# A change to a kernel

A Trainium2 kernel in raw Bass. Each change is traced through the code before it is run; then its result is given, and at the end why.

## The inputs

The reference program's inputs, by name, type and shape:

~~~text
L0_attn_x: float32 [8, 512, 128]
L0_attn_wq: float32 [128, 128]
L0_attn_bq: float32 [128]
L0_attn_wk: float32 [128, 128]
L0_attn_bk: float32 [128]
L0_attn_wv: float32 [128, 128]
L0_attn_bv: float32 [128]
L0_attn_wp: float32 [128, 128]
L0_attn_bp: float32 [128]
L0_ffn_weight: float32 [128, 128]
L0_ffn_bias: float32 [128]
~~~

## The kernel

This version passes the check below. Parts that the changes do not touch are left out, as marked.

~~~python
from contextlib import ExitStack
import numpy as np
import concourse.bass as bass
from concourse import mybir
F32 = mybir.dt.float32
F32R = mybir.dt.float32r
BF16 = mybir.dt.bfloat16
U32 = mybir.dt.uint32
ALU = mybir.AluOpType
ACT = mybir.ActivationFunctionType
X = mybir.AxisListType.X
P = 128
# ... lines 13 to 16 left out
N_HEAD = 16
# ... lines 18 to 21 left out
def build_layer(nc, x, proj_wT, ffn_w, bias_cols, bias_rows, tables, out):
    B, T, C = x.shape
    H, D = N_HEAD, C // N_HEAD
    NT = T // P
    NP = H // 2
    NG = H // 4
    SLOTS = 10
    NB = C // BLOCK
    VW = 32
    assert C == P and D == 8 and NT == 4 and NG == 4 and B % 2 == 0
    q_dram = nc.dram_tensor("q_parts", (2, P, T), F32).ap()
    k_dram = nc.dram_tensor("k_parts", (2, P, T), F32).ap()
    with ExitStack() as ctx:
# ... lines 35 to 38 left out
        def sem(name):
            return ctx.enter_context(nc.semaphore(name))
# ... lines 41 to 47 left out
        WQ, WQS, WK, WKS, WV, WO = range(6)
# ... lines 49 to 56 left out
        xT = sb("xT", [P, T])
        rot_a = sb("rot_a", [P, 2, T])
        rot_b = sb("rot_b", [P, 2, T])
        part_hi = sb("part_hi", [P, 2, T], F32R)
        qs = [sb(f"qs{i}", [P, NP, T], F32R) for i in range(2)]
        ks = [sb(f"ks{i}", [P, NP, 2, T], F32R) for i in range(2)]
        val = [sb(f"val{i}", [P, NT, H, VW]) for i in range(2)]
        negmax = sb("negmax", [P, 2, 2, 2, NT])
        maxrow = sb("maxrow", [16, 2, P], F32R)
        prob = [sb(f"prob{i}", [P, SLOTS, T]) for i in range(2)]
        y_raw = sb("y_raw", [P, 2, T])
        rden = sb("rden", [P, NT, 4])
        y_tok = sb("y_tok", [P, NT, H, D])
# ... lines 70 to 87 left out
        exp_ps = [ps(f"exp_ps{i}", [P, T]) for i in range(2)]
        val_ps = ps("val_ps", [P, T])
        misc = ps("misc", [P, T])
        const_in = sem("const_in")
        fw_in = sem("fw_in")
        x_loaded = sem("x_loaded")
        res_loaded = sem("res_loaded")
        parts_out = sem("parts_out")
        q_stacked = sem("q_stacked")
        k_stacked = sem("k_stacked")
        maxrow_in = sem("maxrow_in")
        stored = sem("stored")
        cleared_k = sem("cleared_k")
        cleared = sem("cleared")
        ones_set = sem("ones_set")
# ... lines 103 to 108 left out
        lo_done = sem("lo_done")
        max_full = sem("max_full")
        max_done = sem("max_done")
        exp_full = sem("exp_full")
# ... lines 113 to 140 left out
        nmr2_done = sem("nmr2_done")
        x2_done = sem("x2_done")
        block = ctx.enter_context(nc.Block())
        x_tiles = x.rearrange("b (i p) c -> b p i c", p=P)
        out_tiles = out.rearrange("b (i p) c -> b p i c", p=P)
# ... lines 146 to 176 stand in the diff
        def load_x(sp, f, use=None):
            if use is not None:
# ... lines 179 to 200 stand in the diff
                    part = r // 2 if which == 0 else r % 2
                    src = dram[part, 64 * s:64 * s + 64, :].rearrange("(p d) t -> d p t", d=D)
                    if which == 0:
                        sp.dma_start(qs[par][rows, :, :].bitcast(F32), src).then_inc(q_stacked, 16)
                    else:
                        sp.dma_start(ks[par][rows, :, s, :].bitcast(F32), src).then_inc(k_stacked, 16)
                if which == 0:
                    m = 64 * s + 32
                    sp.dma_start(qs[par][m:m + 1, :, :].bitcast(F32),
                                 ks[par][m + 8:m + 9, :, s, :].bitcast(F32)).then_inc(q_stacked, 16)
        def store(sp, b):
            sp.wait_ge(x2_done, b + 1)
            sp.dma_start(out_tiles[b], x2[:, :, :]).then_inc(stored, 16)
        @block.sync
        def _(sp):
            load_x(sp, 0)
            sp.dma_start(tab[:, :], tables).then_inc(const_in, 16)
            sp.dma_start(wT[:, :, :], proj_wT).then_inc(const_in, 16)
            sp.dma_start(bcol[:, :], bias_cols).then_inc(const_in, 16)
# ... lines 220 to 244 stand in the diff
        @block.tensor
        def _(pe):
            def transposes(use, src, width=P):
                pe.wait_ge(misc_free, use)
# ... lines 249 to 252 left out
            def turn_x(f, use):
                pe.wait_ge(x_loaded, 16 * (f + 1))
                pe.wait_ge(misc_free, use) if not (isinstance(use, int) and use == 0) else None
                for i in range(NT):
                    last = nc.tensor.transpose(misc[:, i * P:(i + 1) * P], x_in[:, i, :], ident)
                    if i == NT - 2:
                        pass
                last.then_inc(misc_full, 1)
            def project_front(use, w):
                pe.wait_ge(misc_free, use)
                nc.tensor.matmul(misc[:, :], wT[:, w, :], xT[:, :], start=True, stop=True).then_inc(misc_full, 1)
            def project_values(f, use):
                pe.wait_ge(misc_free, use)
                for i in range(NT):
                    last = nc.tensor.matmul(misc[:, i * P:(i + 1) * P], xT[:, i * P:(i + 1) * P],
                                            wT[:, WV, :], start=True, stop=True)
                last.then_inc(misc_full, 1)
            def score_unit(b, g, u, par):
                n = 5 * NG * b + 5 * g + u
# ... lines 272 to 278 stand in the diff
                bank = max_ps[u % 2] if g % 2 == 0 else max_ps[1 - u % 2]
                for j in range(2):
                    if u < 2:
                        parts = [(2 * u + j, 3, 0)]
# ... lines 283 to 286 left out
                    for c, i, at in parts:
                        p, s = head(g, c)
                        width = (i + 1) * P
                        nc.tensor.matmul(bank[:, j, at:at + width], qs[par][:, p, i * P:width],
                                         ks[par][:, p, s, 0:width], start=True, stop=False,
                                         skip_group_check=True)
                        last = nc.tensor.matmul(bank[:, j, at + width - P:at + width], ident_bf[:, :],
                                                causal_bf[:, :], start=False, stop=True,
                                                skip_group_check=True)
                last.then_inc(max_full, 1)
            def softmax_bank(b, g, k, par):
# ... lines 298 to 304 stand in the diff
                elif k < 8:
                    parts = [(k - 4, 3, 0), (k - 4, 1, P)]
                else:
                    parts = [(2 * (k - 8), 2, 0), (2 * (k - 8) + 1, 2, 2 * P)]
                for c, j, at in parts:
                    p, s = head(g, c)
                    last = nc.tensor.matmul(exp_ps[k % 2][:, at:at + T - j * P],
                                            ks[par][:, p, s, j * P:(j + 1) * P],
                                            qs[par][:, p, j * P:T], start=True, stop=True)
# ... lines 314 to 320 stand in the diff
                    if j == 0:
                        pr = prob[g % 2][:, c, :]
                    elif j == 1:
                        pr = prob[g % 2][:, 4 + c, P:T]
# ... lines 325 to 328 left out
                    last = nc.tensor.matmul(val_ps[32 * c:32 * c + VW, j * P:T],
                                            val[par][:, j, 4 * g + c, :], pr, start=j == 0, stop=j == 2,
# ... lines 331 to 333 left out
            def turn_max(b, g, use):
                pe.wait_ge(max_done, 5 * (NG * b + g + 1))
# ... lines 336 to 338 left out
            def turn_y(b, g, use):
                pe.wait_ge(y_copied, NG * b + g + 1)
# ... lines 341 to 363 left out
            pe.wait_ge(const_in, 16 * N_CONST)
            turn_x(0, 0)
            project_front(1, WQ)
            project_front(2, WQS)
# ... lines 368 to 373 stand in the diff
                score_unit(0, 0, u, 0)
# ... lines 375 to 383 stand in the diff
                        if k % 2 == 0:
                            if g < 2:
                                score_unit(b, g + 2, k // 2, par)
                            elif not last:
                                score_unit(b + 1, g - 2, k // 2, 1 - par)
                        if k in (0, 2, 4, 6) and not (first and g == 0):
                            j = (0, 1, 3, 2)[k // 2]
                            if g == 0:
# ... lines 392 to 420 stand in the diff
                            if (g, k) == (1, 2):
                                project_out(misc_at(g, k))
                            if (g, k) == (3, 1):
                                turn_xd(b - 1, misc_at(g, k))
                            if (g, k) == (3, 4):
# ... lines 426 to 436 stand in the diff
            turn_y_back(B - 1, TAIL["y_back"])
            project_out(TAIL["project"])
            turn_xd(B - 1, TAIL["xd"])
            linear(B - 1, TAIL["linear"])
        @block.scalar
        def _(act):
            def copy_misc(use, dst, src=None):
                act.wait_ge(misc_full, use + 1)
                nc.scalar.activation(dst, misc[:, :] if src is None else src, ACT.Copy).then_inc(misc_free, 1)
            def copy_xT(f, use):
                act.wait_ge(misc_full, use + 1)
# ... lines 448 to 460 stand in the diff
                act.wait_ge(misc_free, use + 1)
                for s in range(2):
                    act.dma_start(qs_now[0][64 * s + 32:64 * s + 33, 2 * g:2 * g + 2, :].bitcast(F32),
                                  maxrow[8 * s:8 * s + 8, g % 2, :].bitcast(F32)).then_inc(maxrow_in, 16)
            qs_now = [None]
# ... lines 466 to 472 stand in the diff
            def copy_y(b, g):
                n = NG * b + g
                act.wait_ge(val_full, n + 1)
                nc.scalar.activation(y_raw[:, g % 2, :], val_ps[:, :], ACT.Copy).then_inc(y_copied, 1)
            def norm(b, which, dst, src, ready, done):
                act.wait_ge(ready, b + 1)
                for i in range(NT):
                    last = nc.scalar.activation(dst[:, i, :], src[:, i, :], ACT.Identity,
# ... lines 481 to 497 stand in the diff
                            else:
                                max_rows(b + 1, 0, misc_at(g, k))
                        if k == 7 and not (first and g == 0):
                            if g == 0:
# ... lines 502 to 514 stand in the diff
                            if (g, k) == (1, 7):
                                norm(b - 1, 0, x1, x1, nmr1_done, x1_done)
# ... lines 517 to 532 stand in the diff
            copy_misc(TAIL["xd"], backT[:, :])
            act.wait_ge(stored, 16 * (B - 1))
            norm(B - 1, 1, x2, x2, nmr2_done, x2_done)
        @block.vector
        def _(dve):
# ... lines 538 to 544 stand in the diff
                V.scalar_tensor_tensor(dst, misc[:, :], bcol[:, w:w + 1], sin if sine else cos,
                                       ALU.add, ALU.mult).then_inc(misc_free, 1)
            def set_values(f, use, par):
                dve.wait_ge(misc_full, use + 1)
                if isinstance(f, int) and f < 2:
                    dve.wait_ge(cleared, 7)
                else:
                    dve.wait_ge(val_full, NG * (f - 1))
                bias = brow[:, 0, :].rearrange("p (a h d) -> p a h d", a=1, d=D).broadcast_to([P, NT, H, D])
                V.tensor_tensor(val[par][:, :, :, 0:D],
                                misc[:, :].rearrange("p (i h d) -> p i h d", i=NT, d=D), bias,
                                ALU.add).then_inc(misc_free, 1)
            def row_maxima(b, g, u):
                n = 5 * NG * b + 5 * g + u
# ... lines 559 to 572 left out
            def norm_y(b, g, use):
                dve.wait_ge(misc_full, use + 1)
                src = misc[:, :].rearrange("p (i c w) -> p i c w", i=NT, w=VW)
                V.reciprocal(rden[:, :, :], src[:, :, :, D]).then_inc(rden_set, 1)
                dve.wait_ge(rden_set, NG * b + g + 1)
                r = rden[:, :, :].rearrange("p i (c a) -> p i c a", a=1).broadcast_to([P, NT, 4, D])
                V.tensor_tensor(y_tok[:, :, 4 * g:4 * g + 4, :], src[:, :, :, 0:D], r, ALU.mult)\
# ... lines 580 to 585 left out
            def moments(b, use, which, h, st_done, mv_done):
                dve.wait_ge(misc_free, use + 1)
                for i in range(NT):
                    last = V.bn_stats(stats[:, which, i, :], h[:, i, :])
                last.then_inc(st_done, 1)
                ready = b + 1 if isinstance(b, int) else dve.snap(b + 1)
                dve.wait_ge(ones_set, 1)
                dve.wait_ge(st_done, ready)
                for i in range(NT):
                    last = V.bn_aggr(mv[:, which, i, :], stats[:, which, i, :])
                last.then_inc(mv_done, 1)
            def shift(b, which, rstd_done, done):
                dve.wait_ge(rstd_done, b + 1)
                V.scalar_tensor_tensor(nmr[:, which, :], mv[:, which, :, 0], -1.0, rstd[:, which, :],
# ... lines 600 to 621 left out
            def quantize_weights():
                amx, scl, inv = fw_s[:, 0, :], fw_s[:, 1, :], fw_s[:, 2, :]
                a, m, r, o = (fw_t[:, i, :, :] for i in range(4))
                def spread(v):
                    return v.rearrange("p (n a) -> p n a", a=1).broadcast_to([P, NB, BLOCK])
                def step(n, ins):
                    ins.then_inc(fw_step, 1)
                    dve.wait_ge(fw_step, n)
                step(1, V.tensor_reduce(amx, fw[:, :, :], X, ALU.max, apply_absolute_value=True))
                step(2, V.tensor_scalar(scl, amx, 1.0 / FP6_MAX, SCALE_FLOOR, ALU.mult, ALU.max))
                step(3, V.reciprocal(inv, scl))
                step(4, V.tensor_tensor(a, fw[:, :, :], spread(inv), ALU.mult))
                step(5, V.tensor_scalar(m.bitcast(U32), a.bitcast(U32), EXPONENT_BITS, None, ALU.bitwise_and))
                step(6, V.tensor_scalar(m, m, 1.0, None, ALU.max))
                step(7, V.scalar_tensor_tensor(r, m, MAGIC, a, ALU.mult, ALU.add))
                step(8, V.scalar_tensor_tensor(r, m, -MAGIC, r, ALU.mult, ALU.add))
                step(9, V.scalar_tensor_tensor(o, m, MAGIC_ODD, a, ALU.mult, ALU.add))
                step(10, V.scalar_tensor_tensor(o, m, -MAGIC_ODD, o, ALU.mult, ALU.add))
                step(11, V.tensor_tensor(o, o, r, ALU.min))
                step(12, V.tensor_tensor(o, o, spread(scl), ALU.mult))
            V.memset(ks[0][:, :, :, :].bitcast(F32), 0.0).then_inc(cleared_k, 1)
            dve.wait_ge(const_in, 16 * N_CONST)
            rotate_part(0, 1, 0, 0)
            rotate_part(0, 2, 0, 1)
            rotate_part(0, 3, 1, 0)
            rotate_part(0, 4, 1, 1)
            dve.wait_ge(cleared_k, 1)
            for s in range(2):
# ... lines 650 to 663 stand in the diff
                            if g < 2:
# ... lines 665 to 686 stand in the diff
                            if (g, k) == (1, 3):
                                moments(b - 1, misc_at(1, 2), 0, x1, st1_done, mv1_done)
                            if (g, k) == (1, 6):
                                shift(b - 1, 0, rstd1_done, nmr1_done)
                            if (g, k) == (1, 9):
                                block_scales(b - 1)
                            if (g, k) == (2, 3):
                                magic(b - 1)
                            if (g, k) == (2, 9):
                                lower(b - 1)
                            if (g, k) == (3, 4):
                                add_residual(b - 1, misc_at(g, k), x2, x1_bias, x1b_done)
                            if (g, k) == (3, 5):
# ... lines 700 to 710 stand in the diff
            shift(B - 1, 0, rstd1_done, nmr1_done)
            block_scales(B - 1)
            magic(B - 1)
# ... lines 714 to 718 left out
        def _(gp):
            G = nc.gpsimd
            ready_reg = gp.alloc_register("mask_ready")
            def rotate_sum(f, which, use):
                gp.wait_ge(misc_free, use + 1)
                G.tensor_tensor(rot_a[:, which, :], rot_a[:, which, :], rot_b[:, which, :], ALU.add)\
                    .then_inc(rotated, 1)
            def split_lo(f, which):
                gp.wait_ge(hi_done, 2 * f + 1 + which)
                G.tensor_tensor(rot_b[:, which, :], rot_a[:, which, :], part_hi[:, which, :].bitcast(F32),
                                ALU.subtract).then_inc(lo_done, 1)
            def mask(b, g, m):
                n = NG * SLOTS * b + SLOTS * g
                ready = n + 2 * m + 2
                if not isinstance(n, int):
                    gp.reg_mov(ready_reg, ready)
                    ready = gp.snap(ready_reg)
                gp.wait_ge(masks_cast, 2)
                gp.wait_ge(exp_done, ready)
                pr = prob[g % 2]
                if m < 2:
                    at, pattern = pr[:, 2 * m:2 * m + 2, 0:P], [[0, 2], [1, P]]
                elif m < 4:
                    at, pattern = pr[:, 2 * m:2 * m + 2, 0:2 * P], [[0, 2], [0, 2], [1, P]]
                else:
                    at = pr[:, 8:10, :].rearrange("p j (w c) -> p (j w) c", c=2 * P)[:, :, 0:P]
                    pattern = [[0, 4], [1, P]]
                G.affine_select(out=at, in_=at, compare_op=ALU.is_ge, fill=0.0, base=0, pattern=pattern,
# ... lines 747 to 753 stand in the diff
            def deviation(b, which, ready, mid, done):
                gp.wait_ge(ready, b + 1)
                G.tensor_tensor(vpe[:, which, :], mv[:, which, :, 1], eps4[:, :], ALU.add).then_inc(mid, 1)
                gp.wait_ge(mid, b + 1)
                G.tensor_tensor(rstd[:, which, :], vpe[:, which, :], half4[:, :], ALU.pow).then_inc(done, 1)
            def over_scales(b):
                gp.wait_ge(mxi_done, b + 1)
                inv = mxi[:, :].rearrange("p (n a) -> p n a", a=1).broadcast_to([P, NT * NB, BLOCK])
                G.tensor_tensor(xq[:, :, :], x1[:, :, :].rearrange("p i (n c) -> p (i n) c", c=BLOCK), inv,
# ... lines 763 to 769 stand in the diff
            def round_add(b, odd):
                gp.wait_ge(mag_done, b + 1)
                G.tensor_tensor(rnd[:, odd, :, :], xq[:, :, :], mag[:, odd, :, :], ALU.add).then_inc(add_done, 1)
            def round_sub(b, odd):
                gp.wait_ge(add_done, 2 * b + 1 + odd)
                G.tensor_tensor(rnd[:, odd, :, :], rnd[:, odd, :, :], mag[:, odd, :, :], ALU.subtract)\
                    .then_inc(rnd_done if odd else even_done, 1)
            def dequantize(b):
                gp.wait_ge(min_done, b + 1)
                s = mxs[:, :].rearrange("p (n a) -> p n a", a=1).broadcast_to([P, NT * NB, BLOCK])
                G.tensor_tensor(rnd[:, 1, :, :], rnd[:, 0, :, :], s, ALU.mult).then_inc(xd_done, 1)
            G.memset(qs[0][:, :, :].bitcast(F32), 0.0).then_inc(cleared, 1)
            G.memset(eps4[:, :], LN_EPS).then_inc(cleared, 1)
            G.memset(half4[:, :], -0.5).then_inc(cleared, 1)
            gp.wait_ge(const_in, 16 * N_CONST)
            G.tensor_copy(ident_bf[:, :], ident).then_inc(masks_cast, 1)
            G.tensor_copy(causal_bf[:, :], causal).then_inc(masks_cast, 1)
            rotate_sum(0, 0, 2)
# ... lines 788 to 793 stand in the diff
                last = G.memset(ks[1][64 * s + 32:64 * s + 33, :, s, :].bitcast(F32), 1.0)
            last.then_inc(cleared, 1)
            gp.wait_ge(cleared, 5)
            G.memset(qs[1][:, :, :].bitcast(F32), 0.0).then_inc(cleared, 1)
# ... lines 798 to 817 stand in the diff
                            if (g, k) == (1, 4):
                                deviation(b - 1, 0, mv1_done, vpe1_done, rstd1_done)
                            if (g, k) == (2, 0):
                                over_scales(b - 1)
                            if (g, k) == (2, 1):
                                bias_x1(b - 1)
                            if (g, k) == (2, 4):
                                round_add(b - 1, 0)
                            if (g, k) == (2, 5):
                                round_add(b - 1, 1)
                            if (g, k) == (2, 6):
                                round_sub(b - 1, 0)
                            if (g, k) == (2, 8):
                                round_sub(b - 1, 1)
                            if (g, k) == (3, 0):
# ... lines 833 to 843 stand in the diff
            bias_x1(B - 1)
            round_add(B - 1, 0)
            round_add(B - 1, 1)
# ... lines 847 to 850 left out
def constants(T, C):
    D = C // N_HEAD
    half = D // 2
    i = np.arange(half, dtype=np.float32)
    theta = (np.float32(1.0) / np.power(np.float32(10000.0), np.float32(2.0) * i / np.float32(D))).astype(np.float32)
    angle = np.arange(T, dtype=np.float32)[:, None] * theta[None, :]
    c, s = np.cos(angle).astype(np.float32), np.sin(angle).astype(np.float32)
    d = np.arange(C) % D
# ... lines 859 to 863 left out
def kernel(L0_attn_x, L0_attn_wq, L0_attn_bq, L0_attn_wk, L0_attn_bk, L0_attn_wv, L0_attn_bv, L0_attn_wp,
# ... lines 865 to 868 left out
    B, T, C = x.shape
    D = C // N_HEAD
    o = np.arange(C)
    order = ((o % 64) // D * 2 + o // 64) * D + o % D
# ... lines 873 to 875 left out
    proj = np.ascontiguousarray(np.stack(
        [wq[order].T, wq[swapped].T, wk[order].T, wk[swapped].T, wv.T, wp.T], axis=1))
    cols = np.ascontiguousarray(np.stack([bq[order], bq[swapped], bk[order], bk[swapped]], axis=1))
    rows = np.ascontiguousarray(np.broadcast_to(
        np.stack([np.asarray(L0_attn_bv), np.asarray(L0_attn_bp), np.asarray(L0_ffn_bias)])[None], (P, 3, C)))
# ... lines 881 to 889 left out
~~~

## The check

Each version is built for the chip and then run in the instruction-level simulator with its race detector on. The run must end, and the outputs must be finite and agree with the reference within bounds. A version can fail by a data race, a semaphore race, a deadlock, NaN or inf, wrong values, a read of memory that it has not written, or a refusal by the build. The simulator fills memory that was never written with NaN and refuses most reads of bytes that still belong to an earlier tile.

## Change 1, to the kernel above

~~~diff
--- before.py
+++ after.py
@@ -146,31 +146,34 @@
         EXP_SCALE = float(np.float32(1.0 / np.sqrt(D)))
         N_CONST = 5
         N_PARTS = 4
-        MISC = [((0, 0), "xT"), ((0, 1), "q"), ((0, 2), "max"), ((0, 3), "q_swap"), ((0, 4), "k"),
-                ((0, 5), "k_swap"), ((0, 7), "v"), ((0, 8), "y"),
+        MISC = [((0, 1), "max"), ((0, 7), "v"), ((0, 8), "y"),
                 ((1, 0), "y_back"), ((1, 1), "max"), ((1, 2), "project"), ((1, 9), "y"),
-                ((2, 1), "max"), ((2, 9), "y"),
+                ((2, 1), "max"), ((2, 2), "xT"), ((2, 4), "q"), ((2, 5), "q_swap"), ((2, 7), "k"),
+                ((2, 8), "k_swap"), ((2, 9), "y"),
                 ((3, 1), "xd"), ((3, 2), "max"), ((3, 4), "linear"), ((3, 9), "y")]
-        FRONT = ["xT", "q", "q_swap", "k", "k_swap", "v"]
+        FRONT = ["xT", "q", "q_swap", "k", "k_swap"]
         BACK = ["y_back", "project", "xd", "linear"]
-        N_BEFORE = len(FRONT) + 1
-        def misc_order(first, last):
+        N_BEFORE = 2 * len(FRONT) + 2
+        def misc_order(b):
+            first, last, ahead = is_at(b, 0), is_at(b, B - 1), not (is_at(b, B - 1) or is_at(b, B - 2))
             order = []
             for (g, k), what in MISC:
-                if last and (what in FRONT or (what == "max" and g == NG - 1)):
+                if what in FRONT and not ahead or last and (what == "v" or what == "max" and g == NG - 1):
                     continue
-                if first and (what in BACK or (what == "y" and g == 0)):
+                if first and (what in BACK or what == "y" and g == 0):
                     if what == "y_back":
                         order.append(((1, 0), "weights"))
                     continue
                 order.append(((g, k), what))
             return order
-        N_FIRST = len(misc_order(True, False))
-        N_EACH = len(MISC)
-        def misc_use(b, first, last, g, k):
-            at = [place for place, _ in misc_order(first, last)].index((g, k))
-            return N_BEFORE + at if first else N_BEFORE + N_FIRST + N_EACH * (b - 1) + at
-        N_ALL = N_BEFORE + N_FIRST + N_EACH * (B - 2) + len(misc_order(False, True))
+        def is_at(b, n):
+            return isinstance(b, int) and b == n
+        def misc_use(b, g, k):
+            at = [place for place, _ in misc_order(b)].index((g, k))
+            if isinstance(b, int):
+                return N_BEFORE + sum(len(misc_order(a)) for a in range(b)) + at
+            return N_BEFORE + len(misc_order(0)) + len(MISC) * (b - 1) + at
+        N_ALL = N_BEFORE + sum(len(misc_order(b)) for b in range(B))
         TAIL = {"y": N_ALL, "y_back": N_ALL + 1, "project": N_ALL + 2, "xd": N_ALL + 3, "linear": N_ALL + 4}
         def head(g, c):
             return 2 * g + c // 2, c % 2
@@ -179,22 +182,23 @@
                 sp.wait_ge(misc_full, use + 1)
             sp.dma_start(x_in[:, :, :], x_tiles[f]).then_inc(x_loaded, 16)
         def load_residual(sp, b):
-            if not (isinstance(b, int) and b == 0):
+            if not (is_at(b, 0)):
                 sp.wait_ge(mv1_done, b)
             sp.dma_start(x_res[:, :, :], x_tiles[b]).then_inc(res_loaded, 16)
-        def stack(sp, f, par, which):
+        def write_parts(sp, f, which):
             dram = (q_dram, k_dram)[which]
-            used = NG * SLOTS * (f - 1)
-            arrived = 16 * (N_PARTS * f + 2 * (which + 1))
             sp.wait_ge(lo_done, 2 * f + 1 + which)
             sp.dma_start(dram[0], part_hi[:, which, :].bitcast(F32)).then_inc(parts_out, 16)
             sp.dma_start(dram[1], rot_b[:, which, :]).then_inc(parts_out, 16)
-            if isinstance(f, int) and f < 2:
-                sp.wait_ge(cleared_k, 1)
-                sp.wait_ge(cleared, 3 if f == 0 else 6)
-            else:
-                sp.wait_ge(exp_full, used)
-            sp.wait_ge(parts_out, arrived)
+        def stack(sp, f, par, which):
+            dram = (q_dram, k_dram)[which]
+            if which == 0:
+                if isinstance(f, int) and f < 2:
+                    sp.wait_ge(cleared_k, 1)
+                    sp.wait_ge(cleared, 3 if f == 0 else 6)
+                else:
+                    sp.wait_ge(exp_full, NG * SLOTS * (f - 1))
+            sp.wait_ge(parts_out, 16 * (N_PARTS * f + 2 * (which + 1)))
             for s in range(2):
                 for r in range(4):
                     rows = slice(64 * s + 8 * r, 64 * s + 8 * r + 8)
@@ -220,25 +224,29 @@
             sp.dma_start(brow[:, :, :], bias_rows).then_inc(const_in, 16)
             sp.dma_start(fw[:, :, :], ffn_w.rearrange("o (n c) -> o n c", c=BLOCK)).then_inc(const_in, 16)
             load_x(sp, 1, 0)
-            stack(sp, 0, 0, 0)
-            stack(sp, 0, 0, 1)
-            def body(b, par, first=False, last=False, two_ahead=True):
-                if not last:
+            for which in range(2):
+                write_parts(sp, 0, which)
+                stack(sp, 0, 0, which)
+            write_parts(sp, 1, 0)
+            write_parts(sp, 1, 1)
+            def body(b, par):
+                if not is_at(b, B - 1):
                     stack(sp, b + 1, 1 - par, 0)
                     stack(sp, b + 1, 1 - par, 1)
-                if not first:
+                if not is_at(b, 0):
                     load_residual(sp, b - 1)
-                if two_ahead:
-                    load_x(sp, b + 2, misc_use(b, first, last, 0, 0))
-                if not first:
+                if not (is_at(b, B - 1) or is_at(b, B - 2)):
+                    load_x(sp, b + 2, misc_use(b, 0, 1) - 1)
+                    write_parts(sp, b + 2, 0)
+                    write_parts(sp, b + 2, 1)
+                if not is_at(b, 0):
                     store(sp, b - 1)
-            body(0, 0, first=True)
+            body(0, 0)
             with sp.Fori(1, B - 3, 2) as i:
                 body(i, 1)
                 body(i + 1, 0)
-            body(B - 3, 1, two_ahead=True)
-            body(B - 2, 0, two_ahead=False)
-            body(B - 1, 1, last=True, two_ahead=False)
+            for b in range(B - 3, B):
+                body(b, b % 2)
             load_residual(sp, B - 1)
             store(sp, B - 1)
             sp.wait_ge(stored, 16 * B)
@@ -272,7 +280,7 @@
                 if u == 0:
                     pe.wait_ge(q_stacked, 160 * (b + 1))
                     pe.wait_ge(k_stacked, 128 * (b + 1))
-                if isinstance(b, int) and b == 0 and g == 0 and u < 2:
+                if is_at(b, 0) and g == 0 and u < 2:
                     pass
                 else:
                     pe.wait_ge(max_done, n - 1)
@@ -298,7 +306,7 @@
                 n = NG * SLOTS * b + SLOTS * g + k
                 if k == 0:
                     pe.wait_ge(maxrow_in, 32 * (NG * b + g + 1))
-                if not (isinstance(b, int) and b == 0 and g == 0 and k < 2):
+                if not (is_at(b, 0) and g == 0 and k < 2):
                     pe.wait_ge(exp_done, n - 1)
                 if k < 4:
                     parts = [(k, 0, 0)]
@@ -314,7 +322,7 @@
                 last.then_inc(exp_full, 1)
             def value_part(b, g, j, par):
                 n = NG * b + g
-                if j == 0 and not (isinstance(b, int) and b == 0 and g == 0):
+                if j == 0 and not (is_at(b, 0) and g == 0):
                     pe.wait_ge(y_copied, n)
                 pe.wait_ge(masked, 5 * n + (2, 4, 5, 4)[j])
                 for c in range(4):
@@ -368,6 +376,11 @@
             project_front(3, WK)
             project_front(4, WKS)
             project_values(0, 5)
+            turn_x(1, 6)
+            project_front(7, WQ)
+            project_front(8, WQS)
+            project_front(9, WK)
+            project_front(10, WKS)
             pe.wait_ge(masks_cast, 2)
             pe.wait_ge(ones_set, 1)
             for u in range(5):
@@ -375,9 +388,10 @@
             turn_max(0, 0, N_BEFORE - 1)
             for u in range(5):
                 score_unit(0, 1, u, 0)
-            def body(b, par, first=False, last=False):
+            def body(b, par):
+                first, last, ahead = is_at(b, 0), is_at(b, B - 1), not (is_at(b, B - 1) or is_at(b, B - 2))
                 def misc_at(g, k):
-                    return misc_use(b, first, last, g, k)
+                    return misc_use(b, g, k)
                 for g in range(NG):
                     for k in range(SLOTS):
                         softmax_bank(b, g, k, par)
@@ -392,29 +406,29 @@
                                 value_part(b - 1, NG - 1, j, 1 - par)
                             else:
                                 value_part(b, g - 1, j, par)
-                        if ((g, k), "max") in misc_order(first, last):
+                        if ((g, k), "max") in misc_order(b):
                             if g < 3:
                                 turn_max(b, g + 1, misc_at(g, k))
                             else:
                                 turn_max(b + 1, 0, misc_at(g, k))
-                        if ((g, k), "y") in misc_order(first, last):
+                        if ((g, k), "y") in misc_order(b):
                             if g == 0:
                                 turn_y(b - 1, NG - 1, misc_at(g, k))
                             else:
                                 turn_y(b, g - 1, misc_at(g, k))
-                        if not last:
-                            if (g, k) == (0, 0):
-                                turn_x(b + 1, misc_at(g, k))
-                            if (g, k) == (0, 1):
+                        if ahead:
+                            if (g, k) == (2, 2):
+                                turn_x(b + 2, misc_at(g, k))
+                            if (g, k) == (2, 4):
                                 project_front(misc_at(g, k), WQ)
-                            if (g, k) == (0, 3):
+                            if (g, k) == (2, 5):
                                 project_front(misc_at(g, k), WQS)
-                            if (g, k) == (0, 4):
+                            if (g, k) == (2, 7):
                                 project_front(misc_at(g, k), WK)
-                            if (g, k) == (0, 5):
+                            if (g, k) == (2, 8):
                                 project_front(misc_at(g, k), WKS)
-                            if (g, k) == (0, 7):
-                                project_values(b + 1, misc_at(g, k))
+                        if (g, k) == (0, 7) and not last:
+                            project_values(b + 1, misc_at(g, k))
                         if not first:
                             if (g, k) == (1, 0):
                                 turn_y_back(b - 1, misc_at(g, k))
@@ -426,11 +440,12 @@
                                 linear(b - 1, misc_at(g, k))
                         elif (g, k) == (1, 0):
                             turn_weights(misc_at(g, k))
-            body(0, 0, first=True)
-            with pe.Fori(1, B - 1, 2) as i:
+            body(0, 0)
+            with pe.Fori(1, B - 3, 2) as i:
                 body(i, 1)
                 body(i + 1, 0)
-            body(B - 1, 1, last=True)
+            for b in range(B - 3, B):
+                body(b, b % 2)
             for j in (0, 1, 3, 2):
                 value_part(B - 1, NG - 1, j, 1)
             turn_y(B - 1, NG - 1, TAIL["y"])
@@ -448,13 +463,13 @@
                 nc.scalar.activation(xT[:, :], misc[:, :], ACT.Copy).then_inc(misc_free, 1)
             def split_hi(f, which):
                 act.wait_ge(rotated, 2 * f + 1 + which)
-                if not (isinstance(f, int) and f == 0):
+                if not (is_at(f, 0)):
                     act.wait_ge(parts_out, 16 * N_PARTS * f)
                 nc.scalar.activation(part_hi[:, which, :], rot_a[:, which, :], ACT.Copy).then_inc(hi_done, 1)
             def max_rows(b, g, use):
                 n = NG * b + g
                 act.wait_ge(misc_full, use + 1)
-                if not (isinstance(b, int) and b == 0 and g == 0):
+                if not (is_at(b, 0) and g == 0):
                     act.wait_ge(maxrow_in, 32 * n)
                 nc.scalar.activation(maxrow[:, g % 2, :], misc[0:16, 0:P], ACT.Copy)\
                     .then_inc(misc_free, 1)
@@ -466,7 +481,7 @@
             def exponentials(b, g, k):
                 n = NG * SLOTS * b + SLOTS * g + k
                 act.wait_ge(exp_full, n + 1)
-                if k == 0 and not (isinstance(b, int) and b == 0 and g < 2):
+                if k == 0 and not (is_at(b, 0) and g < 2):
                     act.wait_ge(val_full, NG * b + g - 1)
                 nc.scalar.activation(prob[g % 2][:, k, :], exp_ps[k % 2][:, :], ACT.Exp,
                                      scale=EXP_SCALE).then_inc(exp_done, 1)
@@ -481,17 +496,21 @@
                                                 bias=nmr[:, which, i:i + 1], scale=rstd[:, which, i:i + 1])
                 last.then_inc(done, 1)
             copy_xT(0, 0)
+            copy_xT(1, 6)
             split_hi(0, 0)
             split_hi(0, 1)
+            split_hi(1, 0)
+            split_hi(1, 1)
             qs_now[0] = qs[0]
             max_rows(0, 0, N_BEFORE - 1)
-            def body(b, par, first=False, last=False):
+            def body(b, par):
+                first, last, ahead = is_at(b, 0), is_at(b, B - 1), not (is_at(b, B - 1) or is_at(b, B - 2))
                 def misc_at(g, k):
-                    return misc_use(b, first, last, g, k)
+                    return misc_use(b, g, k)
                 for g in range(NG):
                     for k in range(SLOTS):
                         exponentials(b, g, k)
-                        if ((g, k), "max") in misc_order(first, last):
+                        if ((g, k), "max") in misc_order(b):
                             qs_now[0] = qs[par] if g < 3 else qs[1 - par]
                             if g < 3:
                                 max_rows(b, g + 1, misc_at(g, k))
@@ -502,13 +521,13 @@
                                 copy_y(b - 1, NG - 1)
                             else:
                                 copy_y(b, g - 1)
-                        if not last:
-                            if (g, k) == (0, 0):
-                                copy_xT(b + 1, misc_at(0, 0))
-                            if (g, k) == (0, 6):
-                                split_hi(b + 1, 0)
-                            if (g, k) == (0, 9):
-                                split_hi(b + 1, 1)
+                        if ahead:
+                            if (g, k) == (2, 2):
+                                copy_xT(b + 2, misc_at(g, k))
+                            if (g, k) == (3, 3):
+                                split_hi(b + 2, 0)
+                            if (g, k) == (3, 4):
+                                split_hi(b + 2, 1)
                         if not first:
                             if (g, k) == (1, 0):
                                 copy_misc(misc_at(1, 0), backT[:, :])
@@ -517,16 +536,17 @@
                             if (g, k) == (3, 1):
                                 copy_misc(misc_at(3, 1), backT[:, :])
                             if (g, k) == (3, 8):
-                                if not (isinstance(b, int) and b == 1):
+                                if not (is_at(b, 1)):
                                     act.wait_ge(stored, 16 * (b - 1))
                                 norm(b - 1, 1, x2, x2, nmr2_done, x2_done)
                         elif (g, k) == (1, 0):
                             copy_misc(misc_at(1, 0), fwT[:, :], misc[:, 0:P])
-            body(0, 0, first=True)
-            with act.Fori(1, B - 1, 2) as i:
+            body(0, 0)
+            with act.Fori(1, B - 3, 2) as i:
                 body(i, 1)
                 body(i + 1, 0)
-            body(B - 1, 1, last=True)
+            for b in range(B - 3, B):
+                body(b, b % 2)
             copy_y(B - 1, NG - 1)
             copy_misc(TAIL["y_back"], backT[:, :])
             norm(B - 1, 0, x1, x1, nmr1_done, x1_done)
@@ -538,7 +558,7 @@
             V = nc.vector
             def rotate_part(f, use, which, sine):
                 dve.wait_ge(misc_full, use + 1)
-                if not (isinstance(f, int) and f == 0):
+                if not (is_at(f, 0)):
                     dve.wait_ge(lo_done, 2 * (f - 1) + 1 + which)
                 dst = (rot_b if sine else rot_a)[:, which, :]
                 w = 2 * which + sine
@@ -650,14 +670,19 @@
                 last = V.memset(ks[0][64 * s + 32:64 * s + 33, :, s, :].bitcast(F32), 1.0)
             last.then_inc(ones_set, 1)
             set_values(0, 5, 0)
+            rotate_part(1, 7, 0, 0)
+            rotate_part(1, 8, 0, 1)
+            rotate_part(1, 9, 1, 0)
+            rotate_part(1, 10, 1, 1)
+            quantize_weights()
             for u in range(5):
                 row_maxima(0, 0, u)
             for u in range(5):
                 row_maxima(0, 1, u)
-            quantize_weights()
-            def body(b, par, first=False, last=False):
+            def body(b, par):
+                first, last, ahead = is_at(b, 0), is_at(b, B - 1), not (is_at(b, B - 1) or is_at(b, B - 2))
                 def misc_at(g, k):
-                    return misc_use(b, first, last, g, k)
+                    return misc_use(b, g, k)
                 for g in range(NG):
                     for k in range(SLOTS):
                         if k % 2 == 0:
@@ -665,22 +690,22 @@
                                 row_maxima(b, g + 2, k // 2)
                             elif not last:
                                 row_maxima(b + 1, g - 2, k // 2)
-                        if ((g, k), "y") in misc_order(first, last):
+                        if ((g, k), "y") in misc_order(b):
                             if g == 0:
                                 norm_y(b - 1, NG - 1, misc_at(g, k))
                             else:
                                 norm_y(b, g - 1, misc_at(g, k))
-                        if not last:
-                            if (g, k) == (0, 1):
-                                rotate_part(b + 1, misc_at(g, k), 0, 0)
-                            if (g, k) == (0, 3):
-                                rotate_part(b + 1, misc_at(g, k), 0, 1)
-                            if (g, k) == (0, 4):
-                                rotate_part(b + 1, misc_at(g, k), 1, 0)
-                            if (g, k) == (0, 5):
-                                rotate_part(b + 1, misc_at(g, k), 1, 1)
-                            if (g, k) == (0, 7):
-                                set_values(b + 1, misc_at(g, k), 1 - par)
+                        if ahead:
+                            if (g, k) == (2, 4):
+                                rotate_part(b + 2, misc_at(g, k), 0, 0)
+                            if (g, k) == (2, 5):
+                                rotate_part(b + 2, misc_at(g, k), 0, 1)
+                            if (g, k) == (2, 7):
+                                rotate_part(b + 2, misc_at(g, k), 1, 0)
+                            if (g, k) == (2, 8):
+                                rotate_part(b + 2, misc_at(g, k), 1, 1)
+                        if (g, k) == (0, 7) and not last:
+                            set_values(b + 1, misc_at(g, k), 1 - par)
                         if not first:
                             if (g, k) == (1, 2):
                                 add_residual(b - 1, misc_at(g, k), x1, x_res, xb_done)
@@ -700,11 +725,12 @@
                                 moments(b - 1, misc_at(3, 4), 1, x2, st2_done, mv2_done)
                             if (g, k) == (3, 8):
                                 shift(b - 1, 1, rstd2_done, nmr2_done)
-            body(0, 0, first=True)
-            with dve.Fori(1, B - 1, 2) as i:
+            body(0, 0)
+            with dve.Fori(1, B - 3, 2) as i:
                 body(i, 1)
                 body(i + 1, 0)
-            body(B - 1, 1, last=True)
+            for b in range(B - 3, B):
+                body(b, b % 2)
             norm_y(B - 1, NG - 1, TAIL["y"])
             add_residual(B - 1, TAIL["project"], x1, x_res, xb_done)
             moments(B - 1, TAIL["project"], 0, x1, st1_done, mv1_done)
@@ -747,7 +773,7 @@
                                 channel_multiplier=-1).then_inc(masked, 1)
             def bias_residual(b):
                 gp.wait_ge(res_loaded, 16 * (b + 1))
-                if not (isinstance(b, int) and b == 0):
+                if not (is_at(b, 0)):
                     gp.wait_ge(mv1_done, b)
                 bias = brow[:, 1, :].rearrange("p (a c) -> p a c", a=1).broadcast_to([P, NT, P])
                 G.tensor_tensor(x_res[:, :, :], x_res[:, :, :], bias, ALU.add).then_inc(xb_done, 1)
@@ -763,7 +789,7 @@
                                 ALU.mult).then_inc(xq_done, 1)
             def bias_x1(b):
                 gp.wait_ge(x1_done, b + 1)
-                if not (isinstance(b, int) and b == 0):
+                if not (is_at(b, 0)):
                     gp.wait_ge(mv2_done, b)
                 bias = brow[:, 2, :].rearrange("p (a c) -> p a c", a=1).broadcast_to([P, NT, P])
                 G.tensor_tensor(x1_bias[:, :, :], x1[:, :, :], bias, ALU.add).then_inc(x1b_done, 1)
@@ -788,6 +814,10 @@
             split_lo(0, 0)
             rotate_sum(0, 1, 4)
             split_lo(0, 1)
+            rotate_sum(1, 0, 8)
+            rotate_sum(1, 1, 10)
+            split_lo(1, 0)
+            split_lo(1, 1)
             G.memset(ks[1][:, :, :, :].bitcast(F32), 0.0).then_inc(cleared, 1)
             gp.wait_ge(cleared, 4)
             for s in range(2):
@@ -798,20 +828,21 @@
             for v in val:
                 last = G.memset(v[:, :, :, D:VW], 1.0)
             last.then_inc(cleared, 1)
-            def body(b, par, first=False, last=False):
+            def body(b, par):
+                first, last, ahead = is_at(b, 0), is_at(b, B - 1), not (is_at(b, B - 1) or is_at(b, B - 2))
                 for g in range(NG):
                     for k in range(SLOTS):
                         if k % 2 == 1:
                             mask(b, g, k // 2)
-                        if not last:
-                            if (g, k) == (0, 4):
-                                rotate_sum(b + 1, 0, misc_use(b, first, last, 0, 3))
-                            if (g, k) == (0, 6):
-                                rotate_sum(b + 1, 1, misc_use(b, first, last, 0, 5))
-                            if (g, k) == (0, 7):
-                                split_lo(b + 1, 0)
-                            if (g, k) == (0, 9):
-                                split_lo(b + 1, 1)
+                        if ahead:
+                            if (g, k) == (3, 1):
+                                rotate_sum(b + 2, 0, misc_use(b, 2, 5))
+                            if (g, k) == (3, 2):
+                                rotate_sum(b + 2, 1, misc_use(b, 2, 8))
+                            if (g, k) == (3, 5):
+                                split_lo(b + 2, 0)
+                            if (g, k) == (3, 7):
+                                split_lo(b + 2, 1)
                         if not first:
                             if (g, k) == (1, 1):
                                 bias_residual(b - 1)
@@ -833,11 +864,12 @@
                                 dequantize(b - 1)
                             if (g, k) == (3, 6):
                                 deviation(b - 1, 1, mv2_done, vpe2_done, rstd2_done)
-            body(0, 0, first=True)
-            with gp.Fori(1, B - 1, 2) as i:
+            body(0, 0)
+            with gp.Fori(1, B - 3, 2) as i:
                 body(i, 1)
                 body(i + 1, 0)
-            body(B - 1, 1, last=True)
+            for b in range(B - 3, B):
+                body(b, b % 2)
             bias_residual(B - 1)
             deviation(B - 1, 0, mv1_done, vpe1_done, rstd1_done)
             over_scales(B - 1)
~~~

### Trace

1. Hunks, in order.
- Schedule tables: `MISC` moves xT, q, q_swap, k, k_swap to g = 2. `FRONT` loses "v", `N_BEFORE` becomes 2*5+2 = 12, and `misc_order`/`misc_use` no longer take first and last.
- `stack` is split into `write_parts` (part_hi, rot_b to q_dram/k_dram, `parts_out`) and `stack` (DRAM to qs/ks).
- SP: front 1 is written in the prologue; body b stacks b+1, loads x b+2, writes parts b+2. Loops end at B-3 and three bodies are unrolled.
- PE: prologue gains `turn_x(1, 6)` and four projections; the body runs front b+2 at g = 2. Values stay at (0,7).
- ACT: `copy_xT(1, 6)` and `split_hi(1, ·)` in the prologue; the body splits b+2 at (3,3) and (3,4).
- DVE: four `rotate_part(1, ·)` after `set_values(0, 5, 0)`; `quantize_weights` moves ahead of the row maxima.
- GpSimd: `rotate_sum(1, ·)` and `split_lo(1, ·)` go in before the memsets of ks[1], qs[1] and val.
- Elsewhere `is_at` replaces isinstance tests.

2. Count of misc uses. Prologue: 0 xT, 1 to 4 projections, 5 values, 6 xT, 7 to 10 projections, 11 max. That is 12, and `turn_max(0, 0, N_BEFORE - 1)` is use 11. `MISC` has 3+4+7+4 = 18 entries. Body 0 drops (0,8), project, xd and linear and renames y_back to weights, leaving 14. Body 1 starts at 12+14 = 26; a middle trip b starts at 26+18(b-1), as the symbolic branch says. Bodies B-2 and B-1 drop the five front entries, and the engines guard those with `ahead`. The loop covers b = 1 to B-4, then B-3 to B-1 with par b%2. The numbering agrees.

3. xT. Does a later front overwrite it before values are projected? xT for b+1 is copied in body b-1 at (2,2), read at (0,7) of body b, and rewritten at (2,2) of body b. The rewrite follows a `misc_full` that PE raises after the values matmuls, and PE matmuls complete in program order. In the prologue, use 6 follows use 5 likewise. This holds.

4. x_in. `load_x(sp, b + 2, misc_use(b, 0, 1) - 1)` waits for `misc_full` >= 12 when b = 0. Use 6, which read x_in for front 1, is then done. In body 1 the threshold is 26, beyond the xT use of body 0. This holds.

5. Prologue on each engine, with values. GpSimd first does three memsets: `cleared` = 3. After the casts it runs `rotate_sum(0, 0, 2)` (misc_free >= 3), `split_lo(0, 0)`, `rotate_sum(0, 1, 4)` (misc_free >= 5) and `split_lo(0, 1)`. DVE supplies the rotations as uses 1 to 4 and ACT supplies use 0, so `misc_free` reaches 5 and these pass, with ACT's `split_hi(0, 0)` and `split_hi(0, 1)` supplying hi_done. One question sits before that: ACT now has `copy_xT(1, 6)` ahead of `split_hi(0, 0)`. That copy waits `misc_full` >= 7.

6. Who raises `misc_full` to 7? PE's `turn_x(1, 6)`, which waits `pe.wait_ge(misc_free, use)`, so `misc_free` >= 6. The sixth release is from `set_values(0, 5, 0)` on DVE. That function holds `if isinstance(f, int) and f < 2: dve.wait_ge(cleared, 7)`, and f is 0.

7. Who raises `cleared` to 7? The increments are all GpSimd's: qs[0], eps4 and half4 give 3; then ks[1] 4, the ones rows 5, qs[1] 6, val 7. The thresholds `gp.wait_ge(cleared, 4)` and `gp.wait_ge(cleared, 5)` confirm that numbering. DVE's own memsets signal `cleared_k` and `ones_set`. The fourth increment follows `split_lo(0, 0)`, `split_lo(0, 1)` and the four new front 1 calls in GpSimd program order.

8. Correction to step 5: `split_lo(0, 0)` cannot pass. It waits `hi_done` >= 1, raised by ACT's `split_hi(0, 0)`, which stands behind `copy_xT(1, 6)`. The cycle is: GpSimd `split_lo(0, 0)` waits ACT `split_hi(0, 0)`; ACT stands at `misc_full` >= 7; PE stands at `misc_free` >= 6; DVE stands at `cleared` >= 7; GpSimd has given 3. Each engine has its own instruction stream, and a sequencer's wait holds what follows on it, so nothing goes round the cycle.

9. Does a second cycle exist apart from the ACT order? Yes: `rotate_sum(1, 0, 8)` waits `misc_free` >= 9, which needs DVE's `rotate_part(1, 8, 0, 1)`, placed after the `set_values` that waits `cleared` >= 7. The memsets come after that rotate_sum. Either cycle alone stops the kernel. Before the change, the memsets came right after `split_lo(0, 1)`, needing only uses 0 to 4, and ACT went from `copy_xT(0, 0)` straight to the splits.

10. Could an omitted line break the cycle? The printed DVE prologue runs continuously from the ks[0] memset through `set_values`, the GpSimd one from the first qs[0] memset to `for v in val`, and the ACT one from `copy_xT(0, 0)`. PE's prologue is printed from `turn_x(0, 0)` on. The left-out part of `copy_xT` cannot remove its first printed wait, `act.wait_ge(misc_full, use + 1)`.

11. Remaining places. Prologue `rotate_part(1, 8, 0, 1)` rewrites rot_b[:, 0] after only `lo_done` >= 1 plus misc counts, while `sp.dma_start(dram[1], rot_b[:, which, :])` of front 0 may still read it; nothing printed makes DVE wait for `parts_out`. Likewise `write_parts(sp, 1, 0)` writes q_dram after the stack DMAs of front 0 were issued, without a direct wait for `q_stacked`, and the Trainium skill's page on DMA says that DMAs on one queue are not ordered by it. Both look racy, but both lie behind `set_values`, which never completes. In a steady body the rotations at (2,4) follow row maxima of b+1, whose scores waited for `q_stacked` and `k_stacked`, so the same accesses are ordered there.

12. Weighing. The cycle of step 8 is met on every schedule during the prologue, before any body starts. The possible races of step 11 need instructions that the cycle keeps from running. No earlier fault appears in the executed part: front 0 loads, transposes and projections keep their old waits. The forecast is that the run stops with PE, ACT, DVE and GpSimd waiting on each other, and SP waiting for `lo_done` >= 1.

Verdict before the run: it deadlocks (chance of passing: 2 in 100).

### Result

The version deadlocked.

~~~text
DeadlockException: Deadlock detected!
simulate(): machine quiescent with 45 timeline(s) still parked — deadlock:
  core 0 I-3352: parked on SemWait { wait: SyncWait { sync_type: semaphore, id: 114, ant_name: Some("misc_full"), wait_mode: sem_ge_imm, wait_value: Some(7), wait_reg: None }, receive_overhead_ns: 8 }
  core 0 I-355: parked on SemWait { wait: SyncWait { sync_type: semaphore, id: 115, ant_name: Some("misc_free"), wait_mode: sem_ge_imm, wait_value: Some(6), wait_reg: None }, receive_overhead_ns: 29 }
[cut]
~~~

## Trying a fix

Steps 8 and 9 found it: the message's `misc_full` at 7 is `copy_xT(1, 6)`, and `misc_free` at 6 is `turn_x(1, 6)`. Front 1 is put behind front 0's splits and the memsets. Step 11's reuses, and `stack`'s 96 count, met after both writes are issued, need waits too.

~~~diff
--- before.py
+++ after.py
@@ -199,5 +199,6 @@
                 else:
                     sp.wait_ge(exp_full, NG * SLOTS * (f - 1))
-            sp.wait_ge(parts_out, 16 * (N_PARTS * f + 2 * (which + 1)))
+            ready = 2 * (which + 1) if is_at(f, 0) else N_PARTS
+            sp.wait_ge(parts_out, 16 * (N_PARTS * f + ready))
             for s in range(2):
                 for r in range(4):
@@ -228,4 +229,6 @@
                 write_parts(sp, 0, which)
                 stack(sp, 0, 0, which)
+            sp.wait_ge(q_stacked, 160)
+            sp.wait_ge(k_stacked, 128)
             write_parts(sp, 1, 0)
             write_parts(sp, 1, 1)
@@ -497,7 +500,7 @@
                 last.then_inc(done, 1)
             copy_xT(0, 0)
-            copy_xT(1, 6)
             split_hi(0, 0)
             split_hi(0, 1)
+            copy_xT(1, 6)
             split_hi(1, 0)
             split_hi(1, 1)
@@ -671,4 +674,5 @@
             last.then_inc(ones_set, 1)
             set_values(0, 5, 0)
+            dve.wait_ge(parts_out, 16 * N_PARTS)
             rotate_part(1, 7, 0, 0)
             rotate_part(1, 8, 0, 1)
@@ -815,8 +819,4 @@
             rotate_sum(0, 1, 4)
             split_lo(0, 1)
-            rotate_sum(1, 0, 8)
-            rotate_sum(1, 1, 10)
-            split_lo(1, 0)
-            split_lo(1, 1)
             G.memset(ks[1][:, :, :, :].bitcast(F32), 0.0).then_inc(cleared, 1)
             gp.wait_ge(cleared, 4)
@@ -829,4 +829,8 @@
                 last = G.memset(v[:, :, :, D:VW], 1.0)
             last.then_inc(cleared, 1)
+            rotate_sum(1, 0, 8)
+            rotate_sum(1, 1, 10)
+            split_lo(1, 0)
+            split_lo(1, 1)
             def body(b, par):
                 first, last, ahead = is_at(b, 0), is_at(b, B - 1), not (is_at(b, B - 1) or is_at(b, B - 2))
~~~

Front 0's splits now need only uses 0 to 4, so `cleared` reaches 7 and use 5 is released. `parts_out` at 64 guards rot_b, and `q_stacked` at 160 and `k_stacked` at 128 guard the DRAM parts. From front 1 on, `stack` counts all four writes. None of the added waits depends on front 1's own later work. The remaining risk is a race in the steady bodies, never yet run, or in left-out lines; a pass is likelier than not. Chance of passing: 80 in 100.

The patched version passed the check.

The run confirms that the ring is gone and that the prologue and the bodies which the check runs give no reported race; it was not run on a chip. The patch cures the fault. It also adds order: front 1's part writes wait for front 0's stacking, and `stack` of q now also waits for the k writes, which one count cannot tell apart. No run tested the three sets of added waits alone, so their need rests on the code.

## Why change 1 failed

The rule comes from the code: a wait holds everything behind it on its engine, so a ring of waits never opens.

The old kernel had the same wait of `set_values` for 7, but ACT went straight from `copy_xT(0, 0)` to the splits, and the memsets followed `split_lo(0, 1)`.

A chip would hang too (not run): the Trainium skill's hang page names unsatisfiable semaphore waits as a cause.

The trace in hindsight. The forecast was right. Step 8 decided it, built on steps 6 and 7.

Step 5 is false where it says "these pass" of calls that include `split_lo(0, 0)`, as step 8 corrects. Step 10 rightly found that no left-out line breaks the ring, but it is wrong that `copy_xT` has a left-out part: its wait is printed in the kernel and its activation in the diff.

The races of step 11 were never reached, so the first result leaves them open (not run alone). Step 11 misses a third, which the steady bodies share: `stack` waits for `parts_out` at 96 for front 1's q parts when all four of its writes are already issued, so a k write can stand in for a q write. The patched version orders all three.

To carry over. When prologue work for a later item is put ahead of existing work on several engines, follow each wait that passing code already held back to its increments, and check that none now stands behind the waiter.
